# A change to a kernel

A Trainium2 kernel in raw Bass. Each change is traced through the code before it is run; then its result is given, and at the end why.

## The inputs

From the reference program:

~~~python
kernel_name = 'mk_gnn_preln_d2_gnn_r8_997d68'
~~~

The reference program's inputs, by name, type and shape:

~~~text
x: float32 [6250, 128]
src: int32 [100000]
dst: int32 [100000]
edge_attr_128: float32 [100000, 128]
L0_gnn_W1: float32 [2, 128, 128]
L0_gnn_b1: float32 [2, 128]
L0_gnn_gamma: float32 [2, 128]
L0_gnn_beta: float32 [2, 128]
L0_gnn_W2: float32 [2, 128, 128]
L0_gnn_b2: float32 [2, 128]
L1_gnn_w1a: float32 [128, 128]
L1_gnn_b1a: float32 [128]
L1_gnn_w1b: float32 [128, 128]
L1_gnn_b1b: float32 [128]
L1_gnn_eps1: float32 []
L1_gnn_w2a: float32 [128, 128]
L1_gnn_b2a: float32 [128]
L1_gnn_w2b: float32 [128, 128]
L1_gnn_b2b: float32 [128]
L1_gnn_eps2: float32 []
~~~

## The kernel

This version passes the check below. Parts that the changes do not touch are left out, as marked.

~~~python
from contextlib import ExitStack
from itertools import accumulate, groupby
from math import sqrt
import concourse.bass as bass
from concourse import mybir
ALU = mybir.AluOpType
ACT = mybir.ActivationFunctionType
AX_X = mybir.AxisListType.X
F32 = mybir.dt.float32
I32 = mybir.dt.int32
I16 = mybir.dt.int16
F16 = mybir.dt.float16
BF16 = mybir.dt.bfloat16
P = 128
NODES = 6250
EDGES = 100000
D = 128
EPP = 4
SUP = P * EPP
SUPERS = -(-EDGES // SUP)
TAIL_START = EDGES - SUP
OVERLAP = SUPERS * SUP - EDGES
SLOTS = 4
TURNS = SUPERS // SLOTS
HALVES = (range(0, 2), range(2, SLOTS))
WINDOWS = len(HALVES)
PAIRED = SUPERS // 2
WIN = 160
BLOCKS = -(-NODES // P)
PADDED = BLOCKS * P
ACC = PADDED + WIN
GB = 4
GROUPS = -(-BLOCKS // GB)
FIRST = P
SECOND = SUPERS - FIRST
LAST_BLOCK = NODES - (BLOCKS - 1) * P
SKIP = 34
COUNTED = SKIP * SLOTS
CHUNKS = COUNTED * EPP
CW = 30
CB = BLOCKS * CW
CBANKS = -(-CB // 512)
IOTA = CB + CB % 2
def unit_sizes():
    sizes, c = [], 0
    while c < CHUNKS:
        n = 1
        while n < 16 and c + n < CHUNKS:
            a, b = c * P / EDGES, (c + n + 1) * P / EDGES
            degree = EDGES / (NODES * (a + b))
            if NODES * (b * b - a * a) + 1 + 0.8 * sqrt((n + 1) * P) / degree > CW - 1:
                break
            n += 1
        sizes.append(n)
        c += n
    return sizes
UNIT_SIZES = unit_sizes()
UNITS = len(UNIT_SIZES)
UNIT_END = list(accumulate(UNIT_SIZES))
UNIT_OF = [k for k, n in enumerate(UNIT_SIZES) for _ in range(n)]
UNIT_RUNS = []
for n, same in groupby(range(UNITS), key=lambda k: UNIT_SIZES[k]):
    same = list(same)
    UNIT_RUNS.append((same[0], len(same), UNIT_END[same[0]] - n, n))
KEPT_TURNS = TURNS - SKIP
LEFT_PAIRS = KEPT_TURNS // 2
UPG = 17
KEPT = (LEFT_PAIRS + 1) * UPG
RING = 3
CELL_RING = 8
EDGE_TURNS = 2 * TURNS
LAYER_UNITS = [min(range(UNITS), key=lambda k: abs(2 * UNIT_END[k] - CHUNKS)) + 1, UNITS]
LAYER_CHUNKS = [0] + [UNIT_END[k - 1] for k in LAYER_UNITS]
COUNT_TURNS = TURNS - 2
def turn_chunks(n):
    layer, k = divmod(n, TURNS)
    c0, c1 = LAYER_CHUNKS[layer], LAYER_CHUNKS[layer + 1]
    at = [c0 + (c1 - c0) * min(max(t - 1, 0), COUNT_TURNS) // COUNT_TURNS for t in (k, k + 1)]
    return range(at[0], at[1])
def turn_units(n):
    return [UNIT_OF[c] for c in turn_chunks(n) if c + 1 in UNIT_END]
def hots(n):
    return sum(len(turn_chunks(t)) > 0 for t in range(n + 1))
MOST_CHUNKS = max(len(turn_chunks(n)) for n in range(EDGE_TURNS))
SPLIT = [(0, 13), (13, 25), (25, 37), (37, BLOCKS)]
HALF_B = SPLIT[1][1]
PARTS = 3
LN_EPS = 1e-5
BN_EPS = 1e-5
LAYERS = 4
assert SUPERS % SLOTS == 0 and OVERLAP % EPP == 0 and SECOND <= P
assert FIRST <= COUNTED < SUPERS and UNITS == KEPT and KEPT_TURNS % 2 == 1 and SKIP % 2 == 0
assert CBANKS == 3 and MOST_CHUNKS < CELL_RING and UPG * CW <= 512 and EPP * D == 512
def group_blocks(g):
    return range(g * GB, min((g + 1) * GB, BLOCKS))
def group_cols(g):
    return g * GB * P, len(group_blocks(g)) * P
def real_cols(g):
    c0, n = group_cols(g)
    return min(n, NODES - c0)
def gnn_kernel(nc, x, src, dst, edge_attr, W1, b1, gamma, beta, W2, b2,
               w1a, b1a, w1b, b1b, eps1, w2a, b2a, w2b, b2b, eps2, out):
    with ExitStack() as ctx:
        ctx.enter_context(nc.allow_non_contiguous_dma(reason="columns of biases"))
        def sb(name, shape, dt=F32):
            return ctx.enter_context(nc.sbuf_tensor(name, shape, dt))
        def sem(name):
            return ctx.enter_context(nc.semaphore(name))
        count_store = nc.dram_tensor("count_store", [KEPT, P, CB], F16, kind="Internal").ap()
        table = nc.dram_tensor("node_table", [PADDED, D], F32, kind="Internal").ap()
        ident = sb("ident", [P, P])
        iota_c = sb("iota_c", [P, IOTA], I16)
        round_off = sb("round_off", [P, BLOCKS])
        ones_row = sb("ones_row", [1, P])
        w_first = sb("w_first", [P, LAYERS, D])
        w_second = sb("w_second", [P, LAYERS, D])
        bias_first = sb("bias_first", [P, LAYERS])
# ... lines 118 to 147 left out
        cell_all = sb("cell_all", [P, CHUNKS])
        src_lo_all = sb("src_lo_all", [P, CHUNKS])
        rows_x = sb("rows_x", [P, BLOCKS, D])
        rows_h = sb("rows_h", [P, BLOCKS, D])
        acc = sb("acc", [P, ACC])
        hid_rows = hid[:, :].rearrange("p (b d) -> p b d", d=D)
        ln_tmp = sb("ln_tmp", [P, 3, BLOCKS])
        ln_neg_mean = sb("ln_neg_mean", [P, BLOCKS])
        ln_var = sb("ln_var", [P, BLOCKS])
        ln_rstd = sb("ln_rstd", [P, BLOCKS])
        bn_stats = sb("bn_stats", [P, GROUPS, 6])
        bn_mv = sb("bn_mv", [P, 2])
# ... lines 160 to 162 left out
        bn_tmp = sb("bn_tmp", [P, 1])
        idx = sb("idx", [P, 2, SLOTS, EPP], I32)
        xg = sb("xg", [P, 2, SLOTS, EPP, D])
        first_i = sb("first_i", [1, 2, WINDOWS], I32)
        hot = hid[:, 0:2 * SLOTS * EPP * WIN].rearrange("p (q u j w) -> p q u j w", q=2, u=SLOTS, j=EPP)
        late_hot = rows_h[:, :, :].rearrange("p b d -> p (b d)")[:, 0:2 * SLOTS * EPP * WIN].rearrange(
            "p (q c w) -> p q c w", q=2, w=WIN)
        cell_room = sb("cell_room", [P, max(UPG * HALF_B * CW, CELL_RING * CB)], F16)
        cells = cell_room[:, 0:CELL_RING * CB].rearrange("p (r c) -> p r c", c=CB)
        counts = [cell_room[:, 0:UPG * HALF_B * CW].rearrange("p (s c) -> p s c", s=UPG),
                  hid[:, :].bitcast(F16)[:, 0:UPG * (BLOCKS - HALF_B) * CW].rearrange("p (s c) -> p s c", s=UPG)]
        product = sb("product", [P, UPG, CW])
        count_out = sb("count_out", [P, 2, CB], F16)
        xp_room = sb("xp_room", [P, BLOCKS * PARTS * D], BF16)
        xp = xp_room[:, :].rearrange("p (b q d) -> p b q d", q=PARTS, d=D)
        w_rows = xp_room[:, 0:8 * D].bitcast(F32).rearrange("p (k d) -> p k d", d=D)
        src_hot = xp_room[:, 8 * D:(8 + 2 * MOST_CHUNKS) * D].bitcast(F16).rearrange("p (h j d) -> p h j d", h=2, d=D)
        LN0 = (8 + 2 * MOST_CHUNKS) * D
        ln_stats = xp_room[:, LN0:LN0 + 12 * BLOCKS].bitcast(F32).rearrange("p (b k) -> p b k", k=6)
        RING0 = LN0 + 5 * D
        ea = xp_room[:, RING0:RING0 + 2 * RING * SLOTS * EPP * D].bitcast(F32).rearrange(
            "p (t u j d) -> p t u j d", t=RING, u=SLOTS, j=EPP)
        psG = ctx.enter_context(nc.psum_tensor("psG", [P, 4, 512], F32))
        psA = ctx.enter_context(nc.psum_tensor("psA", [P, 4, 512], F32))
        ea_stage = psA[:, 3, 0:EPP * D]
        iota_bank = psG[:, 2:4, :].rearrange("p k c -> p (k c)").bitcast(I16)
        params_loaded = sem("params_loaded")
        x_loaded = [sem(f"x_loaded{g}") for g in range(GROUPS)]
        src_loaded = sem("src_loaded")
        dst_loaded = sem("dst_loaded")
        consts_made = sem("consts_made")
        pad_cleared = sem("pad_cleared")
        weights_turned = sem("weights_turned")
        weights_ready = sem("weights_ready")
        src_float = sem("src_float")
        src_cells = sem("src_cells")
        src_turned = sem("src_turned")
        src_ready = sem("src_ready")
        loc_float = sem("loc_float")
        loc_turned = sem("loc_turned")
        loc_ready = sem("loc_ready")
        stat_ready = sem("stat_ready")
        base_turned = sem("base_turned")
        unit_step = sem("unit_step")
        shift_ready = sem("shift_ready")
        flag_turned = sem("flag_turned")
        shift_turned = sem("shift_turned")
        flag_ready = sem("flag_ready")
        chunks_turned = sem("chunks_turned")
        cell_shift_ready = sem("cell_shift_ready")
        cell_shift_turned = sem("cell_shift_turned")
        rounds_ready = sem("rounds_ready")
# ... lines 215 to 245 left out
        ea_staged = sem("ea_staged")
# ... lines 247 to 254 left out
        windows_cleared = sem("windows_cleared")
        edges_added = sem("edges_added")
        src_hot_ready = sem("src_hot_ready")
        cells_ready = sem("cells_ready")
# ... lines 259 to 270 left out
        LG = GROUPS
        PARAMS = 16 * (2 * 6 + 4 + 3 + 1 + 2)
        CENTRED = (GROUPS - 4, GROUPS)
        LAG = 2
        NSPLIT = len(SPLIT)
        CHUNK_ROWS = ((0, FIRST), (1, COUNTED - FIRST))
        STAT_COLS = ((0, 0, 0, 3, 2, 0), (1, 0, 3, 1, 0, 256), (2, 1, 0, 1, 1, 256), (3, 1, 1, 3, 3, 0))
        CHUNK_COLS = (((0, 0), (3, 400)), ((2, 0), (3, 432)))
        def load_rounds(eng):
            eng.wait_ge(rounds_ready, 1)
            return eng.value_load(plan_i[0:1, 0:1], min_val=1, max_val=BLOCKS)
        def load_plan(eng):
            eng.wait_ge(plan_ready, 2)
            return (eng.value_load(plan_i[0:1, 1:2], min_val=0, max_val=SKIP),
                    eng.value_load(plan_i[0:1, 2:3], min_val=LEFT_PAIRS, max_val=TURNS // 2),
                    eng.value_load(plan_i[0:1, 3:4], min_val=0, max_val=1))
        def uses_before(layer, q, pairs):
            return (layer - 2) * (pairs + (1 - q))
        def groups_before(layer, pairs):
            return (layer - 2) * (pairs + 1)
        def pair_adds(rounds):
            return rounds * (2 * WINDOWS) + UPG
        def adds_before(layer, pairs, rounds):
            return (layer - 2) * (pairs * pair_adds(rounds) + rounds * WINDOWS + (2 * WINDOWS + UPG))
        block = ctx.enter_context(nc.Block())
        @block.sync
        def _(sp):
            def load_indices(arr, k, loaded):
                half = FIRST * SUP
                sp.dma_start(raw[:, k, :], arr[0:half].rearrange("(s e) -> s e", e=SUP)).then_inc(loaded, 16)
                sp.dma_start(raw[0:SECOND - 1, k + 1, :],
                             arr[half:half + (SECOND - 1) * SUP].rearrange("(s e) -> s e", e=SUP)).then_inc(loaded, 16)
                sp.dma_start(raw[SECOND - 1:SECOND, k + 1, :],
                             arr[TAIL_START:EDGES].rearrange("(s e) -> s e", s=1)).then_inc(loaded, 16)
            load_indices(src, 0, src_loaded)
            sp.wait_ge(pad_cleared, 1)
            for g in range(GROUPS):
# ... lines 308 to 311 left out
                else:
                    sp.dma_start(rows_x[0:LAST_BLOCK, b0, :], x[b0 * P:NODES, :]).then_inc(x_loaded[g], 16)
            load_indices(dst, 2, dst_loaded)
            for l in range(2):
# ... lines 316 to 328 left out
            def load_turn(n):
                k, t = n % TURNS, n % RING
                e0 = k * SLOTS * SUP
                most = SLOTS - 1
                sp.dma_start(ea[:, t, 0:most, :, :].rearrange("p u j d -> p u (j d)"),
                             edge_attr[e0:e0 + most * SUP, :].rearrange("(u p j) d -> p u (j d)", p=P, j=EPP)
                             ).then_inc(ea_loaded[t], 16)
                e1 = min(e0 + most * SUP, TAIL_START)
                sp.dma_start(ea[:, t, most, :, :].rearrange("p j d -> p (j d)"),
                             edge_attr[e1:e1 + SUP, :].rearrange("(p j) d -> p (j d)", j=EPP)
                             ).then_inc(ea_loaded[t], 16)
            def store_table(version):
                for g in range(GROUPS):
                    b0, nb = g * GB, len(group_blocks(g))
                    sp.wait_ge(rows_ready, version * LG + g + 1)
                    sp.dma_start(table_b[:, b0:b0 + nb, :], rows_h[:, b0:b0 + nb, :]).then_inc(table_written, 16)
            def edges(layer):
                for n in range(layer * TURNS, (layer + 1) * TURNS):
                    for k in turn_units(n):
                        sp.wait_ge(count_evicted, k + 1)
                        sp.dma_start(count_store[k], count_out[:, k % 2, :]).then_inc(count_stored[k % 2], 16)
                    if n + RING < EDGE_TURNS:
                        sp.wait_ge(scattered[n % 2], sp.snap(rounds * (n // 2 + 1) + 1))
                        load_turn(n + RING)
            def load_half(layer, k, h):
                group = 0 if isinstance(k, int) else sp.snap(k * use).with_bounds(min_val=0, max_val=LEFT_PAIRS)
                n = sp.snap(k + groups_before(layer, pairs) + 1)
                b = (slice(0, HALF_B * CW), slice(HALF_B * CW, CB))[h]
                sp.wait_ge(counts_used[h], n)
                sp.dma_start(counts[h][:, :, :],
                             count_store[bass.DynSlice(group * UPG, UPG), :, b].rearrange("s p c -> p s c")
                             ).then_inc(counts_loaded[h], 16)
            def load_counts(layer):
                sp.wait_ge(parts_ready, (layer - 1) * NSPLIT)
                load_half(layer, 0, 1)
                with sp.Fori(0, pairs) as k:
                    load_half(layer, k + 1, 0)
                    load_half(layer, k + 1, 1)
# ... lines 367 to 376 left out
            for h in range(2):
                sp.wait_ge(count_stored[h], 16 * len(range(h, UNITS, 2)))
            load_half(2, 0, 0)
            store_table(2)
# ... lines 381 to 384 left out
            for g in range(GROUPS):
# ... lines 386 to 390 left out
                else:
                    sp.dma_start(out[b0 * P:NODES, :], rows_h[0:LAST_BLOCK, b0, :]).then_inc(out_written, 16)
            sp.wait_ge(out_written, 16 * GROUPS)
        @block.gpsimd
        def _(pool):
            nc.gpsimd.memset(rows_x[:, BLOCKS - 1, :], 0.0).then_inc(pad_cleared, 1)
            nc.gpsimd.memset(acc[:, PADDED:ACC], 0.0).then_inc(consts_made, 1)
            nc.gpsimd.memset(small_eps[:, :], LN_EPS).then_inc(consts_made, 1)
            nc.gpsimd.memset(ident[:, :], 0.0).then_inc(consts_made, 1)
            pool.wait_ge(consts_made, 3)
            nc.gpsimd.affine_select(out=ident[:, :], in_=ident[:, :], compare_op=ALU.not_equal, fill=1.0,
                                    base=0, pattern=[[-1, P]], channel_multiplier=1).then_inc(consts_made, 1)
            nc.gpsimd.iota(iota_c[:, :], pattern=[[1, IOTA]], base=0, channel_multiplier=0).then_inc(more_consts, 1)
            nc.gpsimd.iota(round_off[:, :], pattern=[[WIN, BLOCKS]], base=0, channel_multiplier=0,
                           allow_small_or_imprecise_dtypes=True).then_inc(more_consts, 1)
            nc.gpsimd.memset(ones_row[:, :], 1.0).then_inc(more_consts, 1)
            pool.wait_ge(src_ready, 2)
            for layer in range(2):
                pool.wait_ge(table_written, 16 * GROUPS * (layer + 1))
                for n in range(layer * TURNS, (layer + 1) * TURNS):
                    for u in range(SLOTS):
                        h = u // len(HALVES[0])
                        if n >= 2 and u == HALVES[h][0]:
                            pool.wait_ge(summed, (n - 2) * SLOTS + HALVES[h][-1] + 1)
                        for j in range(EPP):
                            s = (n % TURNS) * SLOTS + u
# ... lines 417 to 422 left out
            for layer in range(2, LAYERS):
                pool.wait_ge(table_written, 16 * GROUPS * (layer + 1))
                def turn(k, q):
                    m = pool.snap(k + uses_before(layer, q, pairs))
                    pool.wait_ge(idx_ready[q], pool.snap(k + groups_before(layer, pairs) + 1))
                    pool.wait_ge(reduced[q], pool.snap(m * rounds + 1))
                    pool.sem_inc(slots_opened, 1)
                    for u in range(SLOTS):
                        for j in range(EPP):
                            nc.gpsimd.indirect_dma_start(
                                xg[:, q, u, j, :], None, table,
                                bass.IndirectOffsetOnAxis(ap=idx[:, q, u, j:j + 1], axis=0),
                            ).then_inc(row_gathered[q][u // len(HALVES[0])], 16)
                with pool.Fori(0, pairs) as k:
                    turn(k, 0)
# ... lines 438 to 440 left out
        def _(act):
            act.sem_inc(products_out, 1)
            for half in range(2):
                rows = (FIRST, SECOND)[half]
                act.wait_ge(src_turned, half + 1)
                act.copy(src_all[:, half * FIRST:half * FIRST + rows, :].rearrange("p s j -> p j s"),
                         psG[:, half, :].rearrange("p (j s) -> p j s", j=EPP)[:, :, 0:rows]).then_inc(src_ready, 1)
            def norm_rows(q, version):
                act.wait_ge(ln_var_ready, q + 1)
                act.activation(ln_rstd[:, :], ln_var[:, :], ACT.Sqrt, bias=small_eps[:, 0:1]).then_inc(ln_std_ready, 1)
                if version > 0:
                    act.wait_ge(table_written, 16 * LG * version)
                for g in range(CENTRED[q]):
                    for b in group_blocks(g):
                        last = act.activation(rows_h[:, b, :], rows_x[:, b, :], ACT.Relu, bias=ln_neg_mean[:, b:b + 1])
                    last.then_inc(centred, 1)
            def units_out(n):
                for k in turn_units(n):
                    act.wait_ge(cells_used, UNIT_END[k])
                    if k >= 2:
                        act.wait_ge(count_stored[k % 2], 16 * (k // 2))
                    act.copy(count_out[:, k % 2, :], psA[:, :, :].rearrange("p k c -> p (k c)")[:, 0:CB]
                             ).then_inc(count_evicted, 1)
            def stage_attributes(i):
                n, u = divmod(i, SLOTS)
                if u == 0:
                    act.wait_ge(ea_loaded[n % RING], 32 * (n // RING + 1))
                act.copy(ea_stage, ea[:, n % RING, u, :, :].rearrange("p j d -> p (j d)")).then_inc(ea_staged, 1)
            def edges(layer):
                act.wait_ge(cell_shift_ready, 1)
                stage_attributes(layer * TURNS * SLOTS)
                for n in range(layer * TURNS, (layer + 1) * TURNS):
                    t = n % RING
                    for slots in HALVES:
                        for u in slots:
                            i = n * SLOTS + u
                            act.wait_ge(summed, i + 1)
                            if i + 1 < (layer + 1) * TURNS * SLOTS:
                                stage_attributes(i + 1)
                        half = ea[:, t, slots[0]:slots[-1] + 1, :, :].rearrange("p u j d -> p (u j d)")
                        act.activation(half, half, ACT.Relu).then_inc(msg_ready, 1)
                        if slots == HALVES[0]:
                            units_out(n)
            def first_indices(layer):
                if layer == 2:
                    act.wait_ge(src_ready, 2)
                    act.copy(src_all[:, SUPERS:SUPERS + SLOTS, :],
                             src_all[:, bass.DynSlice((skipped * SLOTS), SLOTS), :]).then_inc(src_ready, 1)
                    act.wait_ge(src_ready, 3)
                for q in range(2):
                    s = act.snap((skipped + q) * SLOTS).with_bounds(min_val=0, max_val=SUPERS - SLOTS)
                    act.copy(idx[:, q, :, :], src_all[:, bass.DynSlice(s, SLOTS), :]).then_inc(idx_ready[q], 1)
            def counted_edges(layer):
                def next_indices(k, q):
                    landed = act.snap((k + uses_before(layer, q, pairs) + 1) * (16 * EPP * len(HALVES[0])))
                    for h in range(WINDOWS):
                        act.wait_ge(row_gathered[q][h], landed)
                    s = act.snap((2 * k + skipped + (q + 2)) * SLOTS).with_bounds(min_val=0, max_val=SUPERS)
                    act.copy(idx[:, q, :, :], src_all[:, bass.DynSlice(s, SLOTS), :]).then_inc(idx_ready[q], 1)
                def product_out(k, adds):
                    g = act.snap(k + groups_before(layer, pairs))
                    act.wait_ge(counts_used[1], act.snap(g + 2))
                    act.wait_ge(added, act.snap(adds + 1))
                    act.copy(product[:, :, :], psA[:, 0, 0:UPG * CW].rearrange("p (s c) -> p s c", s=UPG)
                             ).then_inc(products_out, 1)
                before = act.snap(adds_before(layer, pairs, rounds) + 0 * rounds)
                product_out(0, before)
                with act.Fori(0, pairs) as k:
                    next_indices(k, 0)
                    next_indices(k, 1)
                    product_out(k + 1, act.snap(k * pair_adds(rounds) + rounds * WINDOWS + UPG + before))
            def split_features(layer):
                for c in range(NSPLIT + 1):
                    if c < NSPLIT:
                        a, b = SPLIT[c]
                        act.wait_ge(rows_ready, (layer + 1) * LG)
                        act.activation(xp[:, a:b, 0, :], rows_h[:, a:b, :], ACT.Copy,
                                       scale=use_counts[:, 0:1]).then_inc(hi_ready, 1)
                    if c > 0:
                        a, b = SPLIT[c - 1]
                        act.wait_ge(rest_ready, (layer - 2) * NSPLIT + c)
                        act.copy(xp[:, a:b, 1, :], hid_rows[:, a:b, :]).then_inc(mid_ready, 1)
            def hidden(layer, g):
                c0, w = group_cols(g)
                act.wait_ge(first_done, layer * LG + g + 1)
                bank = g % 4 if layer != 2 else g % 2
                act.activation(hid[:, c0:c0 + w], psG[:, bank, 0:w], ACT.Identity if layer < 2 else ACT.Relu,
                               bias=bias_first[:, layer:layer + 1]).then_inc(hid_ready, 1)
            def second_out(layer, g):
                c0, w = group_cols(g)
                act.wait_ge(second_done, layer * LG + g + 1)
                act.activation(acc[:, c0:c0 + w], psA[:, g % 4, 0:w], ACT.Relu,
                               bias=bias_second[:, layer:layer + 1]).then_inc(next_ready, 1)
            def rows_out(layer, g):
                b0, nb = g * GB, len(group_blocks(g))
                if g == 0:
                    act.wait_ge(table_written, 16 * LG * (1, None, 3)[layer])
                act.wait_ge(rows_turned, layer * LG + g + 1)
                bank = g % 4 if layer != 2 else 2 + g % 2
                act.copy(rows_h[:, b0:b0 + nb, :], psG[:, bank, 0:nb * P].rearrange("p (b d) -> p b d", d=D)
                         ).then_inc(rows_ready, 1)
# ... lines 542 to 561 left out
            for g in range(GROUPS):
                c0, w = group_cols(g)
                act.wait_ge(cols_turned, g + 1)
                act.copy(acc[:, c0:c0 + w], psG[:, g % 4, 0:w]).then_inc(cols_ready, 1)
            act.wait_ge(weights_turned, 1)
            for k in range(4):
                dst_w = (w_first, w_second)[k % 2]
                act.copy(dst_w[:, 2 + k // 2, :], psG[:, 1, k * P:(k + 1) * P]).then_inc(weights_ready, 1)
            act.wait_ge(params_loaded, PARAMS)
            for layer in range(LAYERS):
# ... lines 572 to 584 left out
        def _(dve):
            steps = [0]
            def link(ins):
                steps[0] += 1
                ins.then_inc(vec, 1)
                dve.wait_ge(vec, steps[0])
# ... lines 591 to 595 left out
            def stats_of(g):
                for b in group_blocks(g):
                    last = nc.vector.bn_stats(ln_stats[:, b, :], rows_x[:, b, :])
                return last
            def norm_rows(q):
# ... lines 601 to 608 left out
                nc.vector.scalar_tensor_tensor(out=ln_var[:, :], in0=ln_tmp[:, 2, :], scalar=1.0 / D,
                                               in1=ln_var[:, :], op0=ALU.mult, op1=ALU.add).then_inc(ln_var_ready, 1)
                for g in range(CENTRED[q], GROUPS):
                    for b in group_blocks(g):
# ... lines 613 to 631 left out
            def window_add(window, first, width):
                cols = acc[:, bass.DynSlice(first, width)]
                return nc.vector.tensor_tensor(cols, cols, window, ALU.add)
            def set_iota():
                words = IOTA // 2
                link(nc.vector.tensor_scalar(iota_bank.bitcast(I32)[:, 0:words], iota_c.bitcast(I32)[:, 0:words], 0, None,
                                             ALU.bitwise_or))
            def clear_windows(layer):
                if layer == 0:
                    dve.wait_ge(weights_ready, 4)
                dve.wait_ge(rows_ready, (layer + 1) * LG)
                nc.vector.memset(psG[:, 0:2, :], 0.0).then_inc(windows_cleared, 1)
                nc.vector.memset(first_i[:, :, :], 0).then_inc(windows_cleared, 1)
                dve.wait_ge(windows_cleared, 2 * (layer + 1))
                set_iota()
            def add_windows(q, uses, adds):
                dve.wait_ge(scattered[q], dve.snap(uses + 1))
                dve.wait_ge(firsts_set[q], dve.snap(uses + 1))
                dve.sem_inc(windows_opened, 1)
                for h in range(WINDOWS):
                    first = dve.value_load(first_i[0:1, q, h:h + 1], min_val=0, max_val=NODES)
                    dve.wait_ge(window_added, dve.snap(adds + h + 1))
                    window_add(psG[:, q, h * WIN:(h + 1) * WIN], first, WIN).then_inc(window_added, 1)
            def edge_windows(layer, n):
                q, super0 = n % 2, (n % TURNS) * SLOTS
                pair0 = super0 // 2
                with dve.Fori(0, rounds) as r:
                    uses = dve.snap(rounds * (n // 2) + r)
                    adds = dve.snap((rounds * n + r) * WINDOWS + layer * 2 * WINDOWS)
                    add_windows(q, uses, adds)
                    nc.vector.tensor_scalar(first_i[:, q, :], pair_f[:, pair0:pair0 + WINDOWS],
                                            round_off[0:1, bass.DynSlice(r, 1)], float(NODES),
                                            ALU.add, ALU.min).then_inc(firsts_set[q], 1)
                    loc = loc_all[:, super0:super0 + SLOTS, :].rearrange("p s j -> p (s j)")
                    nc.vector.scalar_tensor_tensor(
                        out=hot[:, q, :, :, :].rearrange("p u j w -> p (u j) w"),
                        in0=loc.unsqueeze(2).broadcast_to((P, SLOTS * EPP, WIN)),
                        scalar=round_off[:, bass.DynSlice(r, 1)],
                        in1=iota_bank[:, 0:WIN].unsqueeze(1).broadcast_to((P, SLOTS * EPP, WIN)),
                        op0=ALU.subtract, op1=ALU.is_equal).then_inc(hot_set[q], 1)
            def count_cells(n):
                chunks = turn_chunks(n)
                if not chunks:
                    return
                slot = hots(n) % 2
                if n >= 2 and turn_chunks(n - 2):
                    dve.wait_ge(cells_used, turn_chunks(n - 2)[-1] + 1)
                elif n >= 3 and turn_chunks(n - 3):
                    dve.wait_ge(cells_used, turn_chunks(n - 3)[-1] + 1)
                nc.vector.tensor_tensor(
                    src_hot[:, slot, 0:len(chunks), :],
                    iota_bank[:, 0:P].unsqueeze(1).broadcast_to((P, len(chunks), P)),
                    src_lo_all[:, chunks[0]:chunks[-1] + 1].unsqueeze(2).broadcast_to((P, len(chunks), P)),
                    ALU.is_equal).then_inc(src_hot_ready, 1)
                for c in chunks:
                    if c >= CELL_RING:
                        dve.wait_ge(cells_used, c - CELL_RING + 1)
                    nc.vector.tensor_scalar(cells[:, c % CELL_RING, :], iota_bank[:, 0:CB], cell_all[:, c:c + 1], None,
                                            ALU.is_equal).then_inc(cells_ready, 1)
            def edges(layer):
                clear_windows(layer)
                for n in range(layer * TURNS, (layer + 1) * TURNS):
                    count_cells(n)
                    for u in range(SLOTS):
                        dve.wait_ge(ea_staged, n * SLOTS + u + 1)
                        dve.wait_ge(gathered[n % 2][u], 16 * EPP * (n // 2 + 1))
                        nc.vector.tensor_tensor(ea[:, n % RING, u, :, :].rearrange("p j d -> p (j d)"), ea_stage,
                                                xg[:, n % 2, u, :, :].rearrange("p j d -> p (j d)"),
                                                ALU.add).then_inc(summed, 1)
                    edge_windows(layer, n)
                end = (layer + 1) * TURNS
                for h, q in enumerate((end % 2, 1 - end % 2)):
                    turns = (end + 1 - q) // 2
                    add_windows(q, dve.snap(rounds * turns), dve.snap(rounds * (end * WINDOWS) + (2 * layer + h) * WINDOWS))
            def add_late_windows(q, uses, adds):
                dve.wait_ge(reduced[q], dve.snap(uses + 1))
                dve.wait_ge(firsts_ready[q], dve.snap(uses + 1))
                dve.sem_inc(windows_opened, 1)
                for h in range(WINDOWS):
                    first = dve.value_load(first_i[0:1, q, h:h + 1], min_val=0, max_val=NODES)
                    dve.wait_ge(added, dve.snap(adds + (h + 1)))
                    window_add(psG[:, q, h * WIN:(h + 1) * WIN], first, WIN).then_inc(added, 1)
            def late_windows(layer, k, q):
                m = dve.snap((k + uses_before(layer, q, pairs)) * rounds)
                a = dve.snap(k * pair_adds(rounds) + q * (rounds * WINDOWS + UPG) + adds_before(layer, pairs, rounds))
                super0 = dve.snap((2 * k + skipped + q) * SLOTS).with_bounds(min_val=0, max_val=SUPERS - SLOTS)
                pair0 = dve.snap((2 * k + skipped + q) * WINDOWS).with_bounds(min_val=0, max_val=PAIRED - WINDOWS)
                with dve.Fori(0, rounds) as r:
                    add_late_windows(q, dve.snap(m + r), dve.snap(r * WINDOWS + a))
                    nc.vector.tensor_scalar(first_i[:, q, :], pair_f[:, bass.DynSlice(pair0, WINDOWS)],
                                            round_off[0:1, bass.DynSlice(r, 1)], float(NODES),
                                            ALU.add, ALU.min).then_inc(firsts_ready[q], 1)
                    loc = loc_all[:, bass.DynSlice(super0, SLOTS), :].rearrange("p s j -> p (s j)")
                    nc.vector.scalar_tensor_tensor(
                        out=late_hot[:, q, :, :], in0=loc.unsqueeze(2).broadcast_to((P, SLOTS * EPP, WIN)),
                        scalar=round_off[:, bass.DynSlice(r, 1)],
                        in1=iota_bank[:, 0:WIN].unsqueeze(1).broadcast_to((P, SLOTS * EPP, WIN)),
                        op0=ALU.subtract, op1=ALU.is_equal).then_inc(hot_ready[q], 1)
            def add_units(layer, k, adds):
                group = dve.snap(k * use).with_bounds(min_val=0, max_val=LEFT_PAIRS)
                firsts = [dve.value_load(unit_i[0:1, bass.DynSlice(group * UPG + w, 1)],
                                         min_val=0, max_val=NODES) for w in range(UPG)]
                dve.wait_ge(products_out, dve.snap(k + (groups_before(layer, pairs) + 2)))
                for w, first in enumerate(firsts):
                    dve.wait_ge(added, dve.snap(adds + (w + 1)))
                    window_add(product[:, w, :], first, CW).then_inc(added, 1)
            def counted_edges(layer):
                dve.wait_ge(table_written, 16 * LG * (layer + 1))
                nc.vector.memset(psG[:, 0:2, :], 0.0).then_inc(windows_cleared, 1)
                nc.vector.memset(first_i[:, :, :], 0).then_inc(windows_cleared, 1)
                dve.wait_ge(windows_cleared, 2 * (layer + 1))
                set_iota()
                before = dve.snap(adds_before(layer, pairs, rounds) + 0 * rounds)
# ... lines 745 to 767 left out
            def mlp(layer):
# ... lines 769 to 805 left out
                else:
                    if layer == 2:
                        nc.vector.tensor_tensor(rows_x[:, :, :], rows_x[:, :, :],
                                                bias_last[:, :].unsqueeze(1).broadcast_to((P, BLOCKS, D)),
                                                ALU.add).then_inc(bias_added, 1)
                    behind = LAG + 1
                    for g in range(GROUPS + (behind if layer == 2 else 0)):
                        if g < GROUPS:
                            c0, w = group_cols(g)
                            dve.wait_ge(second_done, layer * LG + g + 1)
                            nc.vector.tensor_scalar(acc[:, c0:c0 + w], psA[:, g % 4, 0:w],
                                                    bias_second[:, layer:layer + 1], 0.0,
                                                    ALU.add, ALU.max).then_inc(next_ready, 1)
                        if layer == 2 and g >= behind:
                            c0, w = group_cols(g - behind)
# ... lines 821 to 830 left out
            for h, rows in halves:
# ... lines 832 to 840 left out
                nc.vector.tensor_tensor(st[:, 2:3], st[:, 1:2], st[:, 0:1], ALU.subtract).then_inc(stat_ready, 1)
                nc.vector.tensor_scalar(f, f, st[:, 0:1], None, ALU.subtract).then_inc(loc_float, 1)
            for h, rows in halves:
                dve.wait_ge(loc_turned, h + 1)
# ... lines 845 to 864 left out
            for k, m, j, nj, bank, at in STAT_COLS:
                nc.vector.tensor_copy(by_super[:, m, :, j:j + nj],
                                      psA[0:1, bank, at:at + nj * COUNTED].rearrange("o (j s) -> o s j", j=nj)
                                      ).then_inc(unit_step, 1)
            dve.wait_ge(unit_step, len(STAT_COLS))
            for k0, nk, c0, m in UNIT_RUNS:
                for k, op in ((0, ALU.min), (1, ALU.max)):
                    nc.vector.tensor_reduce(unit_f[:, k, k0:k0 + nk],
                                            chunk_f[:, k, c0:c0 + nk * m].rearrange("o (u c) -> o u c", c=m), AX_X, op
                                            ).then_inc(unit_step, 1)
            dve.wait_ge(unit_step, len(STAT_COLS) + 2 * len(UNIT_RUNS))
            for k0, nk, c0, m in UNIT_RUNS:
                nc.vector.tensor_copy(cell_shift_f[:, c0:c0 + nk * m].rearrange("o (u c) -> o u c", c=m),
                                      unit_f[:, 0, k0:k0 + nk].unsqueeze(2).broadcast_to((1, nk, m))).then_inc(unit_step, 1)
            nc.vector.tensor_copy(unit_i[:, :], unit_f[:, 0, :])
            nc.vector.tensor_tensor(unit_f[:, 2, :], unit_f[:, 1, :], unit_f[:, 0, :], ALU.subtract).then_inc(unit_step, 1)
            dve.wait_ge(unit_step, len(STAT_COLS) + 3 * len(UNIT_RUNS) + 1)
            nc.vector.tensor_tensor(cell_shift_f.rearrange("o (s j) -> o s j", j=EPP),
                                    base_f[:, 0:COUNTED].unsqueeze(2).broadcast_to((1, COUNTED, EPP)),
                                    cell_shift_f.rearrange("o (s j) -> o s j", j=EPP), ALU.subtract).then_inc(cell_shift_ready, 1)
            link(nc.vector.tensor_reduce(plan_f[:, 2:3], unit_f[:, 2, :], AX_X, ALU.max))
            nc.vector.tensor_scalar(plan_f[:, 3:4], plan_f[:, 2:3], float(CW), None, ALU.is_lt).then_inc(flag_ready, 1)
            dve.wait_ge(flag_ready, 1)
            nc.vector.tensor_copy(plan_i[:, 3:4], plan_f[:, 3:4])
            nc.vector.tensor_scalar(plan_i[:, 1:2], plan_f[:, 3:4], float(SKIP), None, ALU.mult).then_inc(plan_ready, 1)
            nc.vector.tensor_scalar(plan_i[:, 2:3], plan_f[:, 3:4], -float(SKIP // 2), float(TURNS // 2), ALU.mult,
                                    ALU.add).then_inc(plan_ready, 1)
            dve.wait_ge(flag_turned, 1)
            nc.vector.tensor_copy(use_counts[:, :], psA[:, 2, 0:1]).then_inc(flag_ready, 1)
            dve.wait_ge(chunks_turned, 2)
            for h, rows in CHUNK_ROWS:
                bank, at = CHUNK_COLS[0][h]
                nc.vector.tensor_copy(src_c[:, h * FIRST:h * FIRST + rows, :].rearrange("p s j -> p j s"),
                                      psG[:, bank, at:at + EPP * rows].rearrange("p (j s) -> p j s", j=EPP)).then_inc(src_cells, 1)
            dve.wait_ge(src_cells, 2)
            nc.vector.tensor_scalar(src_hi, src_c, P.bit_length() - 1, None, ALU.arith_shift_right).then_inc(src_cells, 1)
            nc.vector.tensor_scalar(src_c, src_c, P - 1, None, ALU.bitwise_and).then_inc(src_cells, 1)
            dve.wait_ge(src_cells, 4)
            nc.vector.tensor_copy(src_lo_all[:, :].rearrange("p (s j) -> p s j", j=EPP), src_c)
            for h, rows in CHUNK_ROWS:
                bank, at = CHUNK_COLS[1][h]
                part = slice(h * FIRST, h * FIRST + rows)
                nc.vector.scalar_tensor_tensor(
                    out=cell_all[:, :].rearrange("p (s j) -> p j s", j=EPP)[:, :, part],
                    in0=src_hi.rearrange("p s j -> p j s")[:, :, part], scalar=float(CW),
                    in1=psG[:, bank, at:at + EPP * rows].rearrange("p (j s) -> p j s", j=EPP),
                    op0=ALU.mult, op1=ALU.add).then_inc(src_cells, 1)
            dve.wait_ge(src_cells, 6)
            dve.wait_ge(cell_shift_turned, 2)
            for bank in range(2):
                part = slice(bank * 512, min(CHUNKS, (bank + 1) * 512))
                nc.vector.tensor_tensor(cell_all[:, part], cell_all[:, part], psA[:, bank, 0:part.stop - part.start],
                                        ALU.add).then_inc(src_cells, 1)
            dve.wait_ge(src_cells, 8)
            dve.wait_ge(shift_turned, 1)
# ... lines 920 to 932 left out
            for layer in range(LAYERS):
# ... lines 934 to 936 left out
                elif layer == 1:
                    dve.wait_ge(next_ready, 1 * LG)
                else:
                    dve.wait_ge(acc_scaled, LG)
                if layer < 2:
                    edges(layer)
                else:
                    split_features(layer)
                    counted_edges(layer)
# ... lines 946 to 949 left out
        def _(pe):
            for q in range(2):
                pe.sem_inc(scattered[q], 1)
                pe.sem_inc(reduced[q], 1)
            for h in range(2):
                pe.sem_inc(counts_used[h], 1)
            pe.wait_ge(consts_made, 4)
            def turn_indices(tables, ready, bank0, done):
                for h, rows in ((0, FIRST), (1, SECOND)):
                    pe.wait_ge(ready, h + 1)
                    for j in range(EPP):
                        last = nc.tensor.transpose(psG[:, bank0 + h, j * P:j * P + rows],
                                                   flt[0:rows, tables + h, j::EPP], ident[0:rows, 0:rows])
                    last.then_inc(done, 1)
            turn_indices(0, src_float, 0, src_turned)
            pe.wait_ge(src_ready, 2)
            def turn_rows(q):
                for g in range(GROUPS):
                    pe.wait_ge(rows_ready, (0, 2)[q] * LG + g + 1)
                    if g >= 4:
                        pe.wait_ge(cols_ready, q * LG + g - 3)
                    for k, b in enumerate(group_blocks(g)):
                        last = nc.tensor.transpose(psG[:, g % 4, k * P:(k + 1) * P], rows_h[:, b, :], ident[:, :])
                    last.then_inc(cols_turned, 1)
            def build_counts(n):
                chunks = turn_chunks(n)
                for i, c in enumerate(chunks):
                    k = UNIT_OF[c]
                    first, end = UNIT_END[k] - UNIT_SIZES[k], UNIT_END[k]
                    if i == 0:
                        pe.wait_ge(src_hot_ready, hots(n))
                    if c == first and k > 0:
                        pe.wait_ge(count_evicted, k)
                    pe.wait_ge(cells_ready, c + 1)
                    for bank in range(CBANKS):
                        c0 = bank * 512
                        w = min(512, CB - c0)
                        last = nc.tensor.matmul(psA[:, bank, 0:w], src_hot[:, hots(n) % 2, i, :],
                                                cells[:, c % CELL_RING, c0:c0 + w], start=(c == first), stop=(c == end - 1))
                    last.then_inc(cells_used, 1)
            def edge_windows(layer, n):
                q, t = n % 2, n % RING
                pe.wait_ge(msg_ready, (n + 1) * WINDOWS)
                with pe.Fori(0, rounds) as r:
                    pe.wait_ge(hot_set[q], pe.snap(rounds * (n // 2) + r + 1))
                    pe.wait_ge(window_added, pe.snap((rounds * n + r) * WINDOWS + (layer * 2 * WINDOWS + WINDOWS + 1)))
                    for h, slots in enumerate(HALVES):
                        for u in slots:
                            for j in range(EPP):
                                last = nc.tensor.matmul(
                                    psG[:, q, h * WIN:(h + 1) * WIN], ea[:, t, u, j, :], hot[:, q, u, j, :],
                                    start=(u == slots[0] and j == 0), stop=(u == slots[-1] and j == EPP - 1))
                    last.then_inc(scattered[q], 1)
            def edges(layer):
                for n in range(layer * TURNS, (layer + 1) * TURNS):
                    build_counts(n)
                    edge_windows(layer, n)
            def multiply_counts(layer, k, h):
                out_cols = psA[:, 0, 0:UPG * CW].rearrange("p (s c) -> p s c", s=UPG)
                g = pe.snap(k + groups_before(layer, pairs) + 1)
                if h == 0:
                    pe.wait_ge(products_out, g)
                pe.wait_ge(parts_ready, (layer - 2) * NSPLIT + (2, NSPLIT)[h])
                pe.wait_ge(counts_loaded[h], pe.snap(g * 16))
                blocks = (range(0, HALF_B), range(HALF_B, BLOCKS))[h]
                for i, b in enumerate(blocks):
                    for part in range(PARTS):
                        last = nc.tensor.matmul(out_cols, xp[:, b, part, :], counts[h][:, :, i * CW:(i + 1) * CW],
                                                start=(b == 0 and part == 0), stop=(b == BLOCKS - 1 and part == PARTS - 1))
                last.then_inc(counts_used[h], 1)
            def late_windows(layer, k, q):
                uses = pe.snap(k + uses_before(layer, q, pairs))
                landed = pe.snap((uses + 1) * (16 * EPP * len(HALVES[0])))
                m = pe.snap(uses * rounds + 1)
                with pe.Fori(0, rounds) as r:
                    pe.wait_ge(hot_ready[q], pe.snap(m + r))
                    for h, slots in enumerate(HALVES):
                        pe.wait_ge(row_gathered[q][h], landed)
                        for u in slots:
                            for j in range(EPP):
                                last = nc.tensor.matmul(
                                    psG[:, q, h * WIN:(h + 1) * WIN], xg[:, q, u, j, :], late_hot[:, q, u * EPP + j, :],
                                    start=(u == slots[0] and j == 0), stop=(u == slots[-1] and j == EPP - 1))
                    last.then_inc(reduced[q], 1)
            def counted_edges(layer):
                multiply_counts(layer, 0, 0)
                multiply_counts(layer, 0, 1)
                late_windows(layer, 0, 0)
                with pe.Fori(0, pairs) as k:
                    multiply_counts(layer, k + 1, 0)
                    late_windows(layer, k, 1)
                    multiply_counts(layer, k + 1, 1)
                    late_windows(layer, k + 1, 0)
# ... lines 1043 to 1070 left out
            def first_product(layer, g, bank, banks):
                c0, w = group_cols(g)
                if g >= banks:
                    pe.wait_ge(hid_ready, layer * LG + g - banks + 1)
                nc.tensor.matmul(psG[:, bank, 0:w], w_first[:, layer, :], acc[:, c0:c0 + w],
                                 start=True, stop=True).then_inc(first_done, 1)
            def second_product(layer, g):
                c0, w = group_cols(g)
                pe.wait_ge(act_ready if layer < 2 else hid_ready, layer * LG + g + 1)
                if g >= 4:
                    pe.wait_ge(next_ready, layer * LG + g - 3)
                nc.tensor.matmul(psA[:, g % 4, 0:w], w_second[:, layer, :], hid[:, c0:c0 + w],
                                 start=True, stop=True).then_inc(second_done, 1)
            def last_product(layer, g):
                pe.wait_ge(hid_ready, layer * LG + g + 1)
                if g >= 4:
                    pe.wait_ge(rows_ready, LAYERS * LG + g - 3)
                for k, b in enumerate(group_blocks(g)):
                    last = nc.tensor.matmul(psA[:, g % 4, k * P:(k + 1) * P], hid[:, b * P:(b + 1) * P],
                                            w_second[:, layer, :], start=True, stop=True)
                last.then_inc(second_done, 1)
            def to_rows(layer, g, bank, banks):
                pe.wait_ge(next_ready, layer * LG + g + 1)
                if g >= banks:
                    pe.wait_ge(resid_ready if layer == 1 else rows_ready, {0: 1, 1: 0, 2: 3}[layer] * LG + g - banks + 1)
                else:
                    pe.wait_ge(hid_ready, (layer + 1) * LG if layer < 2 else layer * LG + g + 1)
                for k, b in enumerate(group_blocks(g)):
                    last = nc.tensor.transpose(psG[:, bank, k * P:(k + 1) * P], acc[:, b * P:(b + 1) * P], ident[:, :])
                last.then_inc(rows_turned, 1)
# ... lines 1101 to 1126 left out
            for k in range(2):
# ... lines 1128 to 1132 left out
                last.then_inc(chunks_turned, 1)
            pe.wait_ge(cell_shift_ready, 1)
            for bank in range(2):
                part = slice(bank * 512, min(CHUNKS, (bank + 1) * 512))
                nc.tensor.matmul(psA[:, bank, 0:part.stop - part.start], ones_row[0:1, :], cell_shift_f[0:1, part],
                                 start=True, stop=True).then_inc(cell_shift_turned, 1)
            pe.wait_ge(flag_ready, 1)
            nc.tensor.matmul(psA[:, 2, 0:1], ones_row[0:1, :], plan_f[0:1, 3:4], start=True, stop=True).then_inc(flag_turned, 1)
            pe.wait_ge(weights_ready, 4)
            rounds = load_rounds(pe)
# ... lines 1143 to 1152 left out
_INS = ['x', 'src', 'dst', 'edge_attr_128', 'L0_gnn_W1', 'L0_gnn_b1', 'L0_gnn_gamma', 'L0_gnn_beta', 'L0_gnn_W2',
        'L0_gnn_b2', 'L1_gnn_w1a', 'L1_gnn_b1a', 'L1_gnn_w1b', 'L1_gnn_b1b', 'L1_gnn_eps1', 'L1_gnn_w2a',
        'L1_gnn_b2a', 'L1_gnn_w2b', 'L1_gnn_b2b', 'L1_gnn_eps2']
def kernel(**inputs):
# ... lines 1157 to 1162 left out
    for name in _INS:
        a = _np.ascontiguousarray(_np.atleast_1d(_np.asarray(inputs[name])))
        arrays[f"in_{name}_dram"] = a
        args.append(nc.dram_tensor(f"in_{name}_dram", a.shape, _mybir.dt.from_np(a.dtype), kind="ExternalInput").ap())
    out = nc.dram_tensor("out_dram", (NODES, D), F32, kind="ExternalOutput").ap()
# ... lines 1168 to 1171 left out
~~~

## The check

Each version is built for the chip and then run in the instruction-level simulator with its race detector on. The run must end, and the outputs must be finite and agree with the reference within bounds. A version can fail by a data race, a semaphore race, a deadlock, NaN or inf, wrong values, a read of memory that it has not written, or a refusal by the build. The simulator fills memory that was never written with NaN and refuses most reads of bytes that still belong to an earlier tile.

## Change 1, to the kernel above

~~~diff
--- before.py
+++ after.py
@@ -37,10 +37,10 @@
 SKIP = 34
 COUNTED = SKIP * SLOTS
 CHUNKS = COUNTED * EPP
-CW = 30
+CW = 40
 CB = BLOCKS * CW
 CBANKS = -(-CB // 512)
-IOTA = CB + CB % 2
+IOTA = CB // 2
 def unit_sizes():
     sizes, c = [], 0
     while c < CHUNKS:
@@ -48,7 +48,7 @@
         while n < 16 and c + n < CHUNKS:
             a, b = c * P / EDGES, (c + n + 1) * P / EDGES
             degree = EDGES / (NODES * (a + b))
-            if NODES * (b * b - a * a) + 1 + 0.8 * sqrt((n + 1) * P) / degree > CW - 1:
+            if NODES * (b * b - a * a) + 1 + 0.9 * sqrt((n + 1) * P) / degree > CW - 1:
                 break
             n += 1
         sizes.append(n)
@@ -64,10 +64,10 @@
     UNIT_RUNS.append((same[0], len(same), UNIT_END[same[0]] - n, n))
 KEPT_TURNS = TURNS - SKIP
 LEFT_PAIRS = KEPT_TURNS // 2
-UPG = 17
+UPG = 12
 KEPT = (LEFT_PAIRS + 1) * UPG
 RING = 3
-CELL_RING = 8
+CELL_RING = 6
 EDGE_TURNS = 2 * TURNS
 LAYER_UNITS = [min(range(UNITS), key=lambda k: abs(2 * UNIT_END[k] - CHUNKS)) + 1, UNITS]
 LAYER_CHUNKS = [0] + [UNIT_END[k - 1] for k in LAYER_UNITS]
@@ -90,7 +90,8 @@
 LAYERS = 4
 assert SUPERS % SLOTS == 0 and OVERLAP % EPP == 0 and SECOND <= P
 assert FIRST <= COUNTED < SUPERS and UNITS == KEPT and KEPT_TURNS % 2 == 1 and SKIP % 2 == 0
-assert CBANKS == 3 and MOST_CHUNKS < CELL_RING and UPG * CW <= 512 and EPP * D == 512
+assert CB % 2 == 0 and IOTA <= 1024 and MOST_CHUNKS <= CELL_RING and EPP * D == 512
+assert CBANKS == 4 and UPG * CW <= 512 and HALF_B * UPG >= CELL_RING * BLOCKS // 2
 def group_blocks(g):
     return range(g * GB, min((g + 1) * GB, BLOCKS))
 def group_cols(g):
@@ -184,8 +185,8 @@
             "p (t u j d) -> p t u j d", t=RING, u=SLOTS, j=EPP)
         psG = ctx.enter_context(nc.psum_tensor("psG", [P, 4, 512], F32))
         psA = ctx.enter_context(nc.psum_tensor("psA", [P, 4, 512], F32))
-        ea_stage = psA[:, 3, 0:EPP * D]
-        iota_bank = psG[:, 2:4, :].rearrange("p k c -> p (k c)").bitcast(I16)
+        iota_bank = psG[:, 2, :].bitcast(I16)
+        ea_stage = psG[:, 3, 0:EPP * D]
         params_loaded = sem("params_loaded")
         x_loaded = [sem(f"x_loaded{g}") for g in range(GROUPS)]
         src_loaded = sem("src_loaded")
@@ -467,7 +468,7 @@
                     act.wait_ge(ea_loaded[n % RING], 32 * (n // RING + 1))
                 act.copy(ea_stage, ea[:, n % RING, u, :, :].rearrange("p j d -> p (j d)")).then_inc(ea_staged, 1)
             def edges(layer):
-                act.wait_ge(cell_shift_ready, 1)
+                act.wait_ge(windows_cleared, 2 * (layer + 1))
                 stage_attributes(layer * TURNS * SLOTS)
                 for n in range(layer * TURNS, (layer + 1) * TURNS):
                     t = n % RING
@@ -479,8 +480,7 @@
                                 stage_attributes(i + 1)
                         half = ea[:, t, slots[0]:slots[-1] + 1, :, :].rearrange("p u j d -> p (u j d)")
                         act.activation(half, half, ACT.Relu).then_inc(msg_ready, 1)
-                        if slots == HALVES[0]:
-                            units_out(n)
+                    units_out(n)
             def first_indices(layer):
                 if layer == 2:
                     act.wait_ge(src_ready, 2)
@@ -686,8 +686,10 @@
                 for c in chunks:
                     if c >= CELL_RING:
                         dve.wait_ge(cells_used, c - CELL_RING + 1)
-                    nc.vector.tensor_scalar(cells[:, c % CELL_RING, :], iota_bank[:, 0:CB], cell_all[:, c:c + 1], None,
-                                            ALU.is_equal).then_inc(cells_ready, 1)
+                    for h in range(2):
+                        nc.vector.tensor_scalar(cells[:, c % CELL_RING, h * IOTA:(h + 1) * IOTA], iota_bank[:, 0:IOTA],
+                                                float(h * IOTA), cell_all[:, c:c + 1], ALU.add, ALU.is_equal
+                                                ).then_inc(cells_ready, 1)
             def edges(layer):
                 clear_windows(layer)
                 for n in range(layer * TURNS, (layer + 1) * TURNS):
@@ -971,16 +973,19 @@
                     for k, b in enumerate(group_blocks(g)):
                         last = nc.tensor.transpose(psG[:, g % 4, k * P:(k + 1) * P], rows_h[:, b, :], ident[:, :])
                     last.then_inc(cols_turned, 1)
-            def build_counts(n):
+            def build_counts(n, part):
                 chunks = turn_chunks(n)
-                for i, c in enumerate(chunks):
+                ends = [i for i, c in enumerate(chunks) if c + 1 in UNIT_END]
+                cut = ends[0] + 1 if ends else len(chunks)
+                for i in (range(cut), range(cut, len(chunks)))[part]:
+                    c = chunks[i]
                     k = UNIT_OF[c]
                     first, end = UNIT_END[k] - UNIT_SIZES[k], UNIT_END[k]
                     if i == 0:
                         pe.wait_ge(src_hot_ready, hots(n))
                     if c == first and k > 0:
                         pe.wait_ge(count_evicted, k)
-                    pe.wait_ge(cells_ready, c + 1)
+                    pe.wait_ge(cells_ready, 2 * (c + 1))
                     for bank in range(CBANKS):
                         c0 = bank * 512
                         w = min(512, CB - c0)
@@ -1002,8 +1007,9 @@
                     last.then_inc(scattered[q], 1)
             def edges(layer):
                 for n in range(layer * TURNS, (layer + 1) * TURNS):
-                    build_counts(n)
+                    build_counts(n, 0)
                     edge_windows(layer, n)
+                    build_counts(n, 1)
             def multiply_counts(layer, k, h):
                 out_cols = psA[:, 0, 0:UPG * CW].rearrange("p (s c) -> p s c", s=UPG)
                 g = pe.snap(k + groups_before(layer, pairs) + 1)
~~~

### Trace

1. Hunks in order.
 - `CW` 30→40, `IOTA` = `CB // 2`: the shapes of `iota_c`, `count_out`, `cells`, `counts`, `product`, `count_store`.
 - Window margin 0.8→0.9: `UNIT_SIZES`, `UNITS`.
 - `UPG` 17→12, `CELL_RING` 8→6: `KEPT`, `cell_room`.
 - Asserts: `CBANKS == 4`, `MOST_CHUNKS <= CELL_RING`, and others.
 - `iota_bank` becomes psG bank 2 alone; `ea_stage` moves from psA bank 3 to psG bank 3.
 - The scalar engine's `edges` waits on `windows_cleared`, not `cell_shift_ready`.
 - `units_out(n)` moves after both halves.
 - `cells` are written in two halves, so `cells_ready` gets two increments a chunk.
 - `build_counts` is split into parts 0 and 1 around `edge_windows`; the PE waits for `2 * (c + 1)`.

2. Constants. BLOCKS = 49, CB = 1960, CBANKS = 4, IOTA = 980 ≤ 1024. SUPERS = 196, TURNS = 49, CHUNKS = 544, KEPT_TURNS = 15, LEFT_PAIRS = 7, KEPT = 8·12 = 96. Does `UNITS == KEPT` hold? With m = n+1 the break test becomes (2c+m)(8m + 0.6364√m) > 29687.5. The largest start c that permits size m is: 16:105, 15:113, 14:122, 13:133, 12:145, 11:159, 10:175, 9:196, 8:221, 7:253, 6:296, 5:355, 4:444, 3:589.
 Walk: seven 16s reach 112; 15→127; 13→140; 12→152; 11→163; 10,10→183; 9,9→201; three 8s→225 (18 units); five 7s→260 (23); seven 6s→302 (30); eleven 5s→357 (41); twenty-two 4s→445 (63); thirty-three 3s→544 (96). UNITS = 96, as the assert requires.

3. `UNIT_END` contains 272 (after unit 24), so `LAYER_CHUNKS` = [0, 272, 544]. Spread over 47 turns that is 5 or 6 chunks a turn, so MOST_CHUNKS = 6 ≤ 6. The other asserts: 12·40 = 480 ≤ 512; 25·12 = 300 ≥ 147; CB even. All hold.

4. Space and views. `cell_room` is max(12·25·40 = 12000, 6·1960 = 11760) = 12000, down from 12750. The second `counts` view is 12·24·40 = 11520 fp16, where 12240 used to fit in `hid`. `count_out` grows by 1960 bytes; `cell_room` falls by 1500, `iota_c` by 980, `product` by 120. The net is smaller. `src_hot` has 2·6 rows, LN0 = 20·128, RING0 = 25·128 = 3200, and the ring ends at 15488 of 18816. `load_half` slices are 1000 and 960 wide, matching both views.

5. Iota. `set_iota` copies 490 words, 980 int16, into psG bank 2. Readers take `0:WIN`, `0:P` and `0:IOTA`, all below 980. The two halves compare iota + 0 and iota + 980 with `cell_all`, covering 0..1959 once each; fp32 is exact there. The new `tensor_scalar` has one PSUM tensor input, an immediate and an SBUF [P,1] scalar; the Trainium skill's VectorE page permits an fp32 immediate and per-partition scalars. Its output is fp16 in SBUF at byte offset 0 or 1960, aligned. Nothing illegal.

6. `ea_stage` in psG bank 3. The DVE sum takes `ea_stage` from PSUM and `xg` from SBUF, so there is still just one PSUM tensor input. Could the first staging hit older users of bank 3? In setup the DVE reads it through `CHUNK_COLS` at columns 400 and 432; `dve.wait_ge(src_cells, 6)` completes those before `clear_windows`. The column transposes into banks g%4 are read by the scalar engine itself after `cols_turned`. For layer 1, `clear_windows` waits `rows_ready` ≥ 2·LG, after the layer-0 row copies. Only then do the memsets raise `windows_cleared` to 2·(layer+1). That one producer's increments are monotone, so the moved wait is exact.

7. Same-bank collision during edges: windows use psG 0 and 1, iota bank 2 is DVE only, and staging bank 3 alternates through `ea_staged` and `summed`. `stage_attributes(i + 1)` follows `summed` ≥ i+1, so write and read of bank 3 never overlap. After the layer the PE has waited `msg_ready`, which follows the last `summed`, before reusing psG 3.

8. psA bank 3 now takes count columns 1536..1959. Its setup reader is `STAT_COLS`, closed by `unit_step` ≥ 4 before any `cells_ready`. Eviction reads all four banks after `cells_used` ≥ UNIT_END[k], incremented by the last matmul of the chunk, on bank 3; the skill's TensorE page says matmuls complete in program order. The next unit's start waits `count_evicted` ≥ k. No PE write overlaps the copy. Between layers, the DVE passes `next_ready` ≥ LG before layer 1's cells, so the layer-0 second product has left bank 3.

9. Deadlock question for the split. Take a middle turn n with two unit ends (sizes 3, six chunks). Part 0 ends at the first unit end, so a `c == first` in it can occur only at i = 0, whose predecessor ended in turn n−1 and is evicted by `units_out(n-1)` before ACT's turn n. Then `edge_windows(n)` needs `msg_ready` 2(n+1), which ACT gives before `units_out(n)`; `hot_set` and `window_added` come from DVE turn n. Part 1 then waits on the first eviction, which ACT can do since part 0 gave its `cells_used`. ACT next waits for the second end, which part 1 supplies. No cycle.

10. Does the DVE starve? `count_cells(n)` with chunks a..a+5 waits at most for `cells_used` ≥ a, the end of turn n−1. That needs PE part 1 of n−1, which needs `edge_windows(n-1)` and `units_out(n-1)`, all fed by DVE turn n−1 already issued. So it advances. SP: turn n stores units after `count_evicted`, then waits on `scattered` of turn n, incremented before part 1, and loads turn n+3. ACT's `count_stored` wait for unit k needs the store of k−2, in this or an earlier SP turn; at most two units end per turn. It closes.

11. `src_hot` slot reuse with part 1 late: turn n waits for the last chunk of n−2. At n = 50 turns 48 and 49 are empty, and the `elif` waits for turn 47's end; n = 51 reuses turn 47's slot, already covered by that wait. Cell slots are guarded by `c - CELL_RING + 1`. `cells_ready` after chunk 0 is 2, and after 543 is 1088; the PE waits for exactly those values, so both halves have landed.

12. Later layers: `load_half(2, 0, 0)` writes `cell_room` after every `count_stored`, hence after every `cells_used`. Product output is 480 columns in psA bank 0; adds use `UPG` throughout. The last column that the `CW`-wide adds reach is at most 6250+40, inside ACC = 6432. Parts of `counted_edges`, `late_windows`, `mlp`, `norm_rows`, `split_features` and `kernel` are left out, and no guess is made.

13. Weighing: no fault was found. The riskiest accesses are the part-1 matmuls placed after `edge_windows`, closed by `if c == first and k > 0:` with `pe.wait_ge(count_evicted, k)` and by the DVE's `cells_used` waits. The exact `UNITS == KEPT` assert is met at 96. The forecast is a pass.

Verdict before the run: it passes the check (chance of passing: 88 in 100).

### Result

The version passed the check. It also gave the right result on a Trainium2 chip.

## Why change 1 passed

A near version failed with a data race:

~~~text
PsumBankConflict: PSUM bank conflict (core 0): Activation WRITE(psG) and the earlier PE WRITE(psG) both use PSUM bank 3, partitions 0-31, and nothing orders them: the earlier instruction is PE instruction #106 and engine Activation is only synchronized with PE instructions through #89.
Prior Instruction I-20061 :  PE Matmult out=[dt.float32@psG_set+1992:[[2048, 128], [1, 8]]] in=[dt.float32@ident_set:[[128, 8], [1, 8]], dt.float32@hid_set+3968:[[6272, 8], [1, 128]]] start_tensor_calc=True stop_tensor_calc=True is_transpose=True tile_size=(32, 128) tile_position=(0, 0)  update:S[chunks_turned]++1
[cut]
~~~

From that version to this one:

~~~diff
--- before.py
+++ after.py
@@ -469,5 +469,5 @@
                 act.copy(ea_stage, ea[:, n % RING, u, :, :].rearrange("p j d -> p (j d)")).then_inc(ea_staged, 1)
             def edges(layer):
-                act.wait_ge(cell_shift_ready, 1)
+                act.wait_ge(windows_cleared, 2 * (layer + 1))
                 stage_attributes(layer * TURNS * SLOTS)
                 for n in range(layer * TURNS, (layer + 1) * TURNS):
~~~

The easiest place to break is the move of `ea_stage` to psG bank 3. During setup the PE transposes into that bank, ending in `last.then_inc(chunks_turned, 1)`. In the near version the scalar engine's first staging waited only for `cell_shift_ready` and for its own data through `ea_loaded`. The DVE raises that before its own `dve.wait_ge(chunks_turned, 2)`, so it says nothing about those transposes.

The message names the pair: an Activation write and PE instruction #106 (I-20061), with Activation synchronized only through #89. Its offset 1992 is 1536 + 456, that is bank 3, column 456. This is the last 8-column block of the `(3, 432)` entry of `CHUNK_COLS`.

The new `act.wait_ge(windows_cleared, 2 * (layer + 1))` closes it. For layers 0 and 1 the DVE raises `windows_cleared` in `clear_windows` (its `counted_edges` raises it again for the later layers), after it has passed `chunks_turned` and, through `dve.wait_ge(src_cells, 6)`, has finished its own reads of bank 3.

In the passing kernel before the change, `cell_shift_ready` was enough. Staging then used psA bank 3, whose setup reader, the `STAT_COLS` copies, finishes at `unit_step` before that increment.

The deciding rule is the message's: two engines' accesses to one PSUM bank and quadrant need an order. The Trainium skill's PSUM page also states it, disjoint columns included.

The trace in hindsight. The forecast was right. Step 6 decided it: it asks who used bank 3 before the first staging and follows the DVE chain to `windows_cleared`. It lists the setup reads through `CHUNK_COLS` and not the PE transposes before them; `dve.wait_ge(chunks_turned, 2)`, ahead of those reads, completes the chain.

One detail of step 12 is false: it lists `late_windows` among the functions with parts left out, but both printed definitions of it, the DVE's and the PE's, are whole. Recounted: the unit walk gives 96 units, matching `KEPT`; 272 chunks over 47 turns give 5 or 6 a turn; the ring ends at 15488 of 18816; `cells_ready` ends at 1088.

The pass settles the doubts of steps 9 to 11 about the split of `build_counts` in the simulator. The separate chip run gave the right result. For the functions that are left out in part, step 12 makes no guess.

To carry over. When a buffer moves to another PSUM bank, recheck that the wait guarding its first write follows every earlier user of the new bank, setup transposes included; a semaphore that covered the old bank may be raised too early for the new one.
